# A change to a kernel

A Trainium2 kernel in Tile. Each change is traced through the code before it is run; then its result is given, and at the end why.

## The inputs

The reference program's inputs, by name, type and shape:

~~~text
x: float32 [4, 1024, 256]
ctx_1024: float32 [4, 64, 256]
L0_attn_W_qkv: float32 [256, 768]
L0_attn_b_qkv: float32 [768]
L0_attn_W_out: float32 [256, 256]
L0_attn_b_out: float32 [256]
L0_xattn_Wq: float32 [256, 256]
L0_xattn_bq: float32 [256]
L0_xattn_Wk: float32 [256, 256]
L0_xattn_bk: float32 [256]
L0_xattn_Wv: float32 [256, 256]
L0_xattn_bv: float32 [256]
L0_xattn_Wo: float32 [256, 256]
L0_xattn_bo: float32 [256]
L0_ffn_W_fc: float32 [1024, 256]
L0_ffn_ln_w: float32 [1024]
L0_ffn_ln_b: float32 [1024]
L0_ffn_W_proj: float32 [256, 1024]
~~~

## The kernel

This version passes the check below. Parts that the changes do not touch are left out, as marked.

~~~python
from collections import deque
from contextlib import ExitStack
import concourse.bass as bass
import concourse.tile as tile
from concourse import mybir
from concourse.masks import make_identity
from concourse._compat import with_exitstack
F32 = mybir.dt.float32
F32R = mybir.dt.float32r
DRAM = bass.MemoryType.DRAM
AF = mybir.ActivationFunctionType
ALU = mybir.AluOpType
AX = mybir.AxisListType
PSUM = bass.MemoryType.PSUM
B, S, E = 4, 1024, 256
H, D = 16, 16
SK = 64
HID = 1024
P = 128
NT = S // P
NG = 4
NU = B * NG
LN_EPS = 1e-5
GAMMA_EPS = 1e-6
@with_exitstack
def decoder_layer(ctx, tc, a, out):
    nc = tc.nc
    const = ctx.enter_context(tc.tile_pool(name="const", bufs=1))
    main_stack = ExitStack()
    main = main_stack.enter_context(tc.tile_pool(name="main", bufs=1))
    ordered = tc.keep_in_program_order
    def matmul(*args, **kwargs):
        ordered(nc.tensor.matmul(*args, **kwargs))
    def transpose(*args):
        ordered(nc.tensor.transpose(*args))
    def dma(**kwargs):
        ordered(nc.sync.dma_start(**kwargs))
    x_view = a["x"].rearrange("(t p) d -> p t d", p=P)
    x_of = {}
    x_slots = [const.tile([P, NT, E], F32, name=f"x{i}") for i in range(3)]
    def load_x(b, n=1, view=x_view, slot=None):
        step = NT // n
        x_of[b] = x_slots[b % 3 if slot is None else slot]
        for i in range(n):
            sl = slice(i * step, (i + 1) * step)
            dma(
                out=x_of[b][:, sl, :], in_=view[:, b * NT + i * step : b * NT + (i + 1) * step, :]
            )
    def xs(t, n=1):
        return x_of[t // NT][:, t % NT : t % NT + n, :]
    def load_w(name, cols, late=False):
        t = const.tile([P, E // P, cols], F32, name=name)
        issue = dma if late else nc.scalar.dma_start
        issue(out=t, in_=a[name].rearrange("(c p) f -> p c f", p=P))
        return t
    def load_columns(name, cols):
        t = const.tile([P, cols], F32, name=name)
        dma(out=t, in_=a[name])
        return t
    def load_row(name, cols=E):
        t = const.tile([P, cols], F32, name=name)
        nc.gpsimd.dma_start(out=t, in_=a[name].partition_broadcast(P))
        return t
    load_x(0, 4)
    wqk = []
    for name in ("wq", "wk"):
        wide = main.tile([P, E // P, H, 32], F32, tag="q", name=f"{name}_in", bufs=4)
        dma(out=wide, in_=a[name].rearrange("(c p) (h e) -> p c h e", p=P, e=32))
        t = const.tile([P, E // P, H, D], F32, name=name)
# ... lines 70 to 73 left out
    for name in ("bq", "bk"):
        t = const.tile([P, 2], F32, name=f"{name}_c")
# ... lines 76 to 83 left out
    bo = load_row("bo")
    xbv = load_row("xbv")
    xbo = load_row("xbo")
    ident = const.tile([P, P], F32, name="ident")
    make_identity(nc, ident)
    eps_t = const.tile([P, 1], F32, name="eps_t")
    nc.vector.memset(eps_t, LN_EPS)
    kx = const.tile([P, 2, B, 4, SK], F32, name="kx")
    vx = const.tile([P, B, H // 2, 2, 32], F32, name="vx")
# ... lines 93 to 95 left out
    mv3 = const.tile([P, B * NT, 2], F32, name="mv3")
    rs3 = const.tile([P, B * NT], F32, name="rs3")
    kept_stack = ctx.enter_context(ExitStack())
    kept_pool = kept_stack.enter_context(tc.tile_pool(name="kept", bufs=1, space=DRAM))
    x_kept = kept_pool.tile([B * S, E], F32, name="x_kept").rearrange("(t p) d -> p t d", p=P)
    post_stack = ctx.enter_context(ExitStack())
    post_pool = post_stack.enter_context(tc.tile_pool(name="post", bufs=1, side="right"))
    nm_x = post_pool.tile([P, NT // 2, 2, 32, 2], F32, name="nm_x")
    nc.gpsimd.memset(nm_x, 0.0)
    own = post_pool.tile([P, 4], F32, name="own")
    sel_x = post_pool.tile([P, 8, SK], F32R, name="sel_x")
    nm_s = main.tile([P, 4, 2, 32, 2], F32, name="nm_s")
    nc.gpsimd.memset(nm_s, 0.0)
    dram = main_stack.enter_context(tc.tile_pool(name="dram", bufs=1, space=DRAM))
    VW = H * 17 + 16
    v_sb = []
    for i in range(3):
        t = (const if i else main).tile([P, NT, VW], F32, tag=f"v_sb{i}", name=f"v_sb{i}")
# ... lines 114 to 117 left out
    def open_psum(tag, bufs, cols):
        pool = psum_stack.enter_context(tc.tile_pool(name=f"ps_{tag}_{len(ps)}", bufs=bufs, space=PSUM))
        ps[tag] = lambda: pool.tile(cols, F32, tag=tag, name=f"ps_{tag}")
    open_psum("acc", 1, [P, 512])
    NB = 7
    ring_pool = psum_stack.enter_context(tc.tile_pool(name="ps_ring", bufs=1, space=PSUM))
    ring = ring_pool.tile([P, NB, 512], F32, name="ps_ring")
    ring_at = [0]
    def ring_bank():
        i = ring_at[0]
        ring_at[0] = (i + 1) % NB
        return ring[:, i, :]
    ps["ring"] = ring_bank
    state = {"split": False, "banks": "ring"}
    def bank():
        return ps[state["banks"]]()
    def two_banks():
        i = ring_at[0] if state["banks"] == "ring" else NB
        pair = [bank() for _ in range(2)]
        if i + 1 < NB:
            return pair, [(slice(0, 2), ring[:, i : i + 2, :])]
        return pair, [
            (slice(n, n + 1), one.rearrange("p (o f) -> p o f", o=1)) for n, one in enumerate(pair)
        ]
    def product(out, terms, start=True, stop=True):
        n = len(terms)
        strips = [slice(32 * j, 32 * j + 32) for j in range(4)] if state["split"] else [slice(0, P)]
        for i, (lhsT, rhs) in enumerate(terms):
            for r in strips:
                matmul(
                    out[r, :], lhsT=lhsT[:, r], rhs=rhs, start=start and i == 0,
                    stop=stop and i == n - 1,
                )
    def turned(blocks, heads=False):
        n = len(blocks)
        sides = 2 if state["split"] else 1
        w = P // sides
        if state["split"]:
            banks, views = two_banks()
        else:
            banks = [bank()]
            views = [(slice(0, 1), banks[0].rearrange("p (o f) -> p o f", o=1))]
        for i, block in enumerate(blocks):
            for r, pt in enumerate(banks):
                side = slice(w * r, w * r + w)
                to = pt[:, i * w : (i + 1) * w]
                if heads and sides == 2:
                    to = pt.rearrange("p (j t e) -> p t j e", j=2, e=32)[:, i, :, :]
                transpose(to, block[side, :], ident[side, side])
        if heads:
            h = NG // sides
            split = "p r (j t e) -> p (r j) t e" if sides == 2 else "p r (t j e) -> p (r j) t e"
            return sides, [
                (slice(h * r.start, h * r.stop), v.rearrange(split, j=h, e=32)[:, :, 0:n, :])
                for r, v in views
            ]
        return sides, [
            (r, v[:, :, 0 : n * w].rearrange("p r (b i) -> p r b i", i=w)) for r, v in views
        ]
    def turned_tokens(copy, dst, src, n, whole=False):
        step = min(n, 4) if state["split"] else 2
        for k0 in range(0, n, step):
            sides, views = turned([src(c, k0 + k) for c in range(2) for k in range(step)])
            if whole and step == n:
                place = dst.rearrange("p c (k r i) -> p r (c k) i", r=sides, i=P // sides)
                for r, v in views:
                    copy(place[:, r, :, :], v)
                continue
            place = dst[:, :, k0 * P : (k0 + step) * P].rearrange(
                "p c (k r i) -> p r c k i", r=sides, i=P // sides
            )
            for r, v in views:
                for n_r in range(r.start, r.stop):
                    copy(
                        place[:, n_r, :, :, :],
                        v[:, n_r - r.start, :, :].rearrange("p (c k) i -> p c k i", c=2),
                    )
    def ln_stats(pool, mv, blocks):
        for i, t in blocks:
            st = pool.tile([P, 6], F32, tag="bn", name="bn", bufs=3)
            nc.vector.bn_stats(out=st, in_=xs(t)[:, 0, :])
            nc.vector.bn_aggr(out=mv[:, i, :], in_=st)
    def ln_rstd(pool, rs, mv):
        n = mv.shape[1]
        sd = pool.tile([P, n], F32, tag="sd", name="sd", bufs=2)
        nc.scalar.activation(sd, mv[:, :, 1], AF.Sqrt, bias=eps_t[:, 0:1])
        nc.vector.reciprocal(out=rs, in_=sd)
    def ln_normalised(pool, mv, rs, i, t, n):
        xn = pool.tile([P, n, E], F32, tag="xn", name="xn", bufs=2)
        if state["split"]:
            nmr = pool.tile([P, n], F32, tag="nmr", name="nmr", bufs=2)
            nc.vector.scalar_tensor_tensor(
                nmr, mv[:, i : i + n, 0], -1.0, rs[:, i : i + n], ALU.mult, ALU.mult
            )
            for k in range(n):
                nc.scalar.activation(
                    xn[:, k, :], xs(t + k)[:, 0, :], AF.Identity, bias=nmr[:, k : k + 1],
                    scale=rs[:, i + k : i + k + 1],
                )
            return xn
        for k in range(n):
            nc.vector.tensor_scalar(
                xn[:, k, :], xs(t + k)[:, 0, :], mv[:, i + k, 0:1], rs[:, i + k : i + k + 1],
                ALU.subtract, ALU.mult,
            )
        return xn
    def ln_transposed(dst, xn, whole=False):
        turned_tokens(
            nc.scalar.copy, dst, lambda c, k: xn[:, k, c * P : (c + 1) * P], xn.shape[1], whole
        )
    def ln_transposed_parts(dst, xn):
        def copy(to, v):
            nc.scalar.copy(to, v)
            nc.vector.tensor_tensor(
                dst[1].rearrange("p c (k r i) -> p r c k i", r=1, i=P)[:, 0, :, :, :], v,
                to.bitcast(F32), ALU.subtract,
            )
        turned_tokens(copy, dst[0], lambda c, k: xn[:, k, c * P : (c + 1) * P], 2)
    def add_row(t, row, n=2):
        for t in range(t, t + n, 2):
            nc.gpsimd.tensor_tensor(
                xs(t, 2), xs(t, 2),
                row.rearrange("p (o d) -> p o d", o=1).to_broadcast([P, 2, E]), ALU.add,
            )
    def head_proj(dst, w, bias, g, src, cols):
        pq = bank()[:, 0 : cols.stop - cols.start]
        product(pq, [(w[:, c, g * P : (g + 1) * P], src[:, c, cols]) for c in range(2)])
        nc.scalar.activation(dst[:, cols], pq, AF.Identity, bias=bias[:, g : g + 1])
    def normalised(dst, acc_sb):
        sides, views = turned([acc_sb[:, n * P : (n + 1) * P] for n in range(4)], heads=True)
        for heads, v in views:
            n = heads.stop - heads.start
            r = post_pool.tile([P, n, 4, 1], F32, tag="r", name="r", bufs=3)
            nc.vector.reciprocal(out=r, in_=v[:, :, :, 0:1])
            nc.vector.tensor_tensor(
                dst.rearrange("p t j e -> p j t e")[:, heads, :, :], v[:, :, :, 1 : 1 + D],
                r.to_broadcast([P, n, 4, D]), ALU.mult,
            )
    def transposed_blocks(src, n):
        t = post_pool.tile([P, 2, n * P], F32, tag="ao", name="ao")
        turned_tokens(nc.scalar.copy, t, src, n, whole=True)
        return t
    def out_proj(ao, k, n, w, t):
        py = bank()
        for i in range(n):
            cols = slice((k + i) * P, (k + i + 1) * P)
            product(py[:, i * E : (i + 1) * E], [(ao[:, c, cols], w[:, c, :]) for c in range(2)])
        nc.vector.tensor_tensor(
            xs(t, n), xs(t, n), py[:, 0 : n * E].rearrange("p (n d) -> p n d", n=n), ALU.add
        )
    xnT_of, qk_of, split_of, m_of, pieces_of = {}, {}, {}, {}, {}
    def ln1(b):
        mv = main.tile([P, NT, 2], F32, tag="mv1", name="mv1", bufs=2)
        rs = main.tile([P, NT], F32, tag="rs1", name="rs1", bufs=2)
        xnT_of[b] = xnT = main.tile([P, 2, S], F32, tag="xnT", name="xnT")
# ... lines 273 to 284 left out
    def project(b, c):
        split_of[b, c] = [
            dram.tile([2, P, S], F32, tag=f"kept_{name}", name=f"kept_{name}", bufs=6) for name in "qk"
        ]
        first = (b, c) == (0, 0)
        for side, half in ((0, 0), (1, 0), (1, 1), (0, 1)):
            w, bias = (wq, wk)[side], bqk[("bq", "bk")[side]][:, c : c + 1]
            hl = main.tile([P, 2, 512], F32, tag="exp" if first and half else "hl", name="hl", bufs=4 if first and half else 2)
            width = 256 if state["split"] else 512
            for i0 in range(0, 512, width):
# ... lines 295 to 300 left out
                nc.scalar.activation(hl[:, 0, part].bitcast(F32R), pq, AF.Identity, bias=bias)
                nc.vector.scalar_tensor_tensor(
                    hl[:, 1, part], pq, bias, hl[:, 0, part], ALU.add, ALU.subtract
                )
            cols = slice(half * 512, (half + 1) * 512)
# ... lines 306 to 308 left out
    def fetch(u):
# ... lines 310 to 312 left out
        for pair in range(2):
            q = main.tile([P, S], F32R, tag="q", name="q", bufs=4)
            k = main.tile([P, S], F32R, tag="k", name="k", bufs=4)
            pairs.append((q, k))
            kept_q, kept_k = split_of[b, g // 2]
            f0 = 64 * (g % 2) + 32 * pair
            def parts(t, kept, order, n, cols, issue, f0=f0):
                for i, part in enumerate(order):
                    r, f = 64 * n + 16 * i, f0 + 16 * n
                    issue(out=t[r : r + 16, cols].bitcast(F32), in_=kept[part, f : f + 16, cols])
# ... lines 323 to 337 left out
    def values(b):
        for i in range(NT):
            yield "cols+"
            pv = bank()[:, 0:E]
            tokens = slice(i * P, (i + 1) * P)
            product(pv, [(xnT_of[b][:, c, tokens], wv[:, c, :]) for c in range(2)])
            nc.scalar.copy(
                v_sb[b % 3][:, i, 0 : H * 17].rearrange("p (h e) -> p h e", e=17)[:, :, 1:17],
                pv.rearrange("p (h e) -> p h e", h=H),
            )
    def maxima(u):
        mx = main.tile([P, NT, NG, 2], F32, tag="mx", name="mx", bufs=2)
        m_of[u] = []
        for half in range(2):
            order = [(t, pair) for t in range(half * 4, half * 4 + 4) for pair in range(2)]
            if u == 0 and half == 0:
                order.sort(key=lambda at: at[1])
            for t, pair in order:
                q, k = qk_of[u][pair]
                for kh in range(2):
                    sides, views = two_banks()
                    for n, pm in enumerate(sides):
                        r = slice(64 * n, 64 * n + 64)
                        matmul(
                            pm, lhsT=q[r, t * P : (t + 1) * P],
                            rhs=k[r, kh * 512 : (kh + 1) * 512], start=True, stop=True,
                        )
                    for n, v in views:
                        nc.vector.tensor_reduce(
                            mx[:, t, 2 * pair + n.start : 2 * pair + n.stop, kh], v, AX.X, ALU.max
                        )
                    if kh == 1 and (t, pair) == order[-1]:
                        turning.append(turn_maxima(u, mx[:, half * 4 : half * 4 + 4, :, :]))
                    yield
    def turn_maxima(u, mx):
        nm = main.tile([P, 4, NG], F32, tag="nm", name="nm", bufs=2)
        nc.vector.tensor_reduce(nm, mx, AX.X, ALU.max, negate=True)
        by_side = nm.rearrange("p t (a n) -> p t n a", a=2)
        dst = nm_s[:, :, :, 0:2, :]
        nc.vector.tensor_copy(dst[:, :, :, :, 0].bitcast(F32R), by_side)
        nc.vector.tensor_tensor(dst[:, :, :, :, 1], by_side, dst[:, :, :, :, 0], ALU.subtract)
        yield
        sides, views = turned(
            [nm_s[:, n, :, :, :].rearrange("p n a l -> p (n a l)") for n in range(4)]
        )
        mT = main.tile([P, 512], F32R, tag="mT", name="mT", bufs=3)
        for r, v in views:
            nc.scalar.copy(mT.rearrange("p (k r i) -> p r k i", r=sides, k=4)[:, r, :, :], v)
        m_of[u].append(mT)
    def by_head(dst, name, tag):
        wide = post_pool.tile([P, 2, 512], F32, tag=tag, name=f"{name}_in")
        dma(out=wide, in_=a[name].rearrange("(c p) f -> p c f", p=P))
        for i in range(2):
            heads = wide[:, i, :].rearrange("p (c q s n e) -> p c s q n e", c=2, q=2, s=2, n=2)
            for c in range(2):
                for s in range(2):
                    nc.gpsimd.tensor_copy(
                        dst[:, i, 128 * c + 64 * s : 128 * c + 64 * s + 64].rearrange(
                            "p (q n e) -> p q n e", q=2, n=2
                        ),
                        heads[:, c, s, :, :, 1 : 1 + D],
                    )
    def head_columns(name):
        t = const.tile([P, 2], F32, name=name)
        src = a[name].rearrange("(s n e) (c q) -> s q n e c", s=2, n=2, q=2)
        for s in range(2):
            for q in range(2):
                r = 64 * s + 32 * q
                dma(out=t[r : r + 32, :], in_=src[s, q, :, 1 : 1 + D, :])
        return t
    def context():
        yield "free"
        wk_x = post_pool.tile([P, 2, 256], F32, tag="ao", name="xwk")
        by_head(wk_x, "xwk", "q2")
        yield "free"
        tmp = post_pool.tile([P, 4, NG * NG * D], F32, tag="attx", name="ctx_in")
# ... lines 414 to 416 left out
        nc.vector.tensor_reduce(own, ident.rearrange("p (s j i) -> p j s i", s=2, j=4), AX.XY, ALU.add)
        one = post_pool.tile([P, 32], F32, tag="one", name="one")
        nc.vector.tensor_reduce(one, ident.rearrange("p (s h l) -> p h s l", s=2, l=2), AX.XY, ALU.add)
        nc.vector.tensor_copy(
            sel_x, one[:, 0:8].rearrange("p (h o) -> p h o", o=1).to_broadcast([P, 8, SK])
        )
        for c in range(2):
# ... lines 424 to 428 left out
            for j in range(4):
                nc.vector.tensor_scalar(
# ... lines 431 to 433 left out
        for b in range(B):
# ... lines 435 to 443 left out
            for n in range(2):
                r = slice(64 * n, 64 * n + 64)
                nc.vector.tensor_tensor(
# ... lines 447 to 450 left out
    def value_bias():
        yield "free"
        wide = main.tile([P, 2, P], F32, tag="hl", name="bv_wide", bufs=2)
        nc.gpsimd.tensor_copy(
            wide, late["bv"].rearrange("p (c o) -> p c o", o=1).to_broadcast([P, 2, P])
        )
        yield "cols"
        pt = bank()[:, 0:E]
        product(pt, [(wide[:, c, :], late["wo"][:, c, :]) for c in range(2)])
        nc.vector.scalar_tensor_tensor(bo, pt, 1.0 / 16.0, bo, ALU.mult, ALU.add)
    att_of = {}
    def post(b):
# ... lines 463 to 465 left out
        add_row(t0, bo, NT)
        def projected(src, w, first, n):
            for i in range(0, n, 4):
                yield "rows+" if i else "rows"
                ao = transposed_blocks(lambda c, k: src(c, i + k), 4)
                m = 1 if state["split"] else 2
                for k in range(0, 4, m):
                    yield "cols+" if k else "cols"
                    out_proj(ao, k, m, w, first + i + k)
# ... lines 475 to 477 left out
        mv = post_pool.tile([P, NT, 2], F32, tag="mv2", name="mv2")
        rs = post_pool.tile([P, NT], F32, tag="rs2", name="rs2")
# ... lines 480 to 484 left out
        for half in range(2):
            h0 = half * 4
            xnT = post_pool.tile([P, 2, 512], F32, tag="xn2T", name="xn2T")
# ... lines 488 to 492 left out
            q2 = post_pool.tile([P, 2, 512], F32, tag="q2", name="q2")
# ... lines 494 to 498 left out
            nm = post_pool.tile([P, 4, 2, 8], F32, tag="nm2", name="nm2")
            for t in range(4):
# ... lines 501 to 509 left out
                for s, v in views:
                    nc.vector.tensor_reduce(
                        nm[:, t, s, :], v.rearrange("p s (h k) -> p s h k", k=SK), AX.X, ALU.max,
                        negate=True,
                    )
            yield "free"
            dst = nm_x[:, :, :, 0:8, :]
            nc.vector.tensor_copy(dst[:, :, :, :, 0].bitcast(F32R), nm)
            nc.vector.tensor_tensor(dst[:, :, :, :, 1], nm, dst[:, :, :, :, 0], ALU.subtract)
# ... lines 519 to 522 left out
            mT = post_pool.tile([P, 512], F32R, tag="mTx", name="mTx")
            for r, v in views:
                nc.scalar.copy(mT.rearrange("p (k r i) -> p r k i", r=sides, k=4)[:, r, :, :], v)
            att = post_pool.tile([P, 4, NG, NG * D], F32, tag="attx", name="attx")
            before = None
            for g in range(NG):
# ... lines 529 to 543 left out
                ex = post_pool.tile([P, 2, 512], F32, tag="xn2T", name="ex")
                for p, v in views:
                    nc.scalar.activation(ex[:, p, :], v, AF.Exp, scale=0.25)
# ... lines 547 to 556 left out
                oT = post_pool.tile([P, 512], F32, tag="oT", name="oT", bufs=2)
                nc.scalar.copy(oT, pa)
# ... lines 559 to 573 left out
    class Line:
        def __init__(self):
            self.work, self.end, self.credit, self.tag, self.slot = deque(), 0, 0.0, None, -2
        def add(self, gen, pieces):
            self.work.append([gen, pieces])
            if len(self.work) == 1:
                self.advance()
        def advance(self):
            while self.work:
                self.tag = next(self.work[0][0], None)
                if self.tag is not None:
                    return
                self.work.popleft()
        def grow(self, now):
            left = sum(max(pieces, 1) for _, pieces in self.work)
            self.credit = min(self.credit + left / max(self.end - now, 1), 3.0) if left else 0.0
        def step(self, free=0.0):
            if "free" not in self.tag or free:
                self.credit -= 1.0
                self.work[0][1] -= 1
            self.advance()
        def flush(self):
            while self.work:
                self.step()
            self.credit = 0.0
# ... lines 599 to 620 left out
    yrow = const.tile([P, E], F32, name="yrow")
    def ternary(name, *shape):
        yield "free"
        w = const.tile([P, *shape], F32R, tag=f"v_sb{1 + len(ternaries)}", name=f"{name}_3")
        ternaries.append(w)
        flat = main.tile([P, 2 * HID], F32, tag="xnT", name="raw")
# ... lines 627 to 631 left out
        parts = [slice(i, i + 512) for i in range(0, n, 512)]
        part = main.tile([P, len(parts)], F32, tag="part", name="part")
        for i, cols in enumerate(parts):
            yield "free"
            nc.vector.tensor_reduce(
                part[:, i : i + 1], flat[:, cols], AX.X, ALU.add, apply_absolute_value=True
            )
        ones = main.tile([P, P], F32, tag="rs1", name="ones", bufs=2)
        nc.vector.memset(ones, 1.0)
        yield "cols"
        pt = bank()
        product(pt[:, 0 : len(parts)], [(ones, part)])
        thr = main.tile([P, 2], F32, tag="thr", name="thr")
        nc.vector.tensor_reduce(thr[:, 0:1], pt[:, 0 : len(parts)], AX.X, ALU.add)
        nc.vector.tensor_scalar(thr[:, 0:1], thr[:, 0:1], 1.0 / (P * n), GAMMA_EPS, ALU.mult, ALU.add)
        nc.vector.tensor_scalar(thr[:, 1:2], thr[:, 0:1], -0.5, None, ALU.mult)
        nc.vector.tensor_scalar(thr[:, 0:1], thr[:, 0:1], 0.5, None, ALU.mult)
        for cols in parts:
            yield "free"
            neg = main.tile([P, 512], F32, tag="hl", name="neg", bufs=2)
            nc.vector.tensor_scalar(neg, flat[:, cols], thr[:, 1:2], None, ALU.is_lt)
            nc.vector.scalar_tensor_tensor(
# ... lines 654 to 656 left out
    def bias_row():
        yield "free"
        wide = main.tile([P, HID // P, P], F32, tag="hl", name="lnb_wide", bufs=2)
        nc.gpsimd.tensor_copy(
            wide, late["lnb"].rearrange("p (c o) -> p c o", o=1).to_broadcast([P, HID // P, P])
        )
        yield "cols"
        pt = bank()
        w = ternaries[1].bitcast(F32)
        product(pt[:, 0:E], [(wide[:, c, :], w[:, c, :]) for c in range(HID // P)])
        nc.vector.tensor_copy(yrow, pt[:, 0:E])
    def run(gen):
        for _ in gen:
            pass
    late = {}
    def late_loads():
# ... lines 673 to 681 left out
        late["bv"] = const.tile([P, 2], F32, name="bv")
        dma(out=late["bv"], in_=a["bv"].rearrange("(c p) -> p c", p=P))
        late["xwq"] = const.tile([P, 2, E], F32, name="xwq")
        by_head(late["xwq"], "xwq", "xn2T")
        yield
    def weigh(u, half, kb, exps, acc):
# ... lines 688 to 696 left out
        oT = post_pool.tile([P, 512], F32, tag="oT", name="oT", bufs=2)
        nc.scalar.copy(oT, acc)
        def finish():
            pairs = att_of.setdefault(b, [])
            if g % 2 == 0 and half == 0:
                pairs.append(post_pool.tile([P, NT, 2, NG * D], F32, tag="att", name="att", bufs=3))
            dst = pairs[g // 2][:, half * 4 : half * 4 + 4, g % 2, :]
            normalised(dst.rearrange("p t (j e) -> p t j e", j=NG), oT)
            if g == NG - 1 and half == 1:
                later.add(post(b), POST)
        urgent.append(finish)
    POST = 64
    first, parts = ln1(0), project(0, 0)
# ... lines 710 to 717 left out
    sel_f = post_pool.tile([P, 2, P], F32, tag="xn", name="sel_f", bufs=2)
    nc.gpsimd.memset(sel_f, 0.0)
    sel = main.tile([P, 2, P], F32R, name="sel")
    for pair in range(2):
        for n in range(2):
            c = 64 * n + 2 * pair
            for i in range(2):
                nc.vector.tensor_tensor(
                    sel_f[:, pair, :], sel_f[:, pair, :], ident[:, c + i : c + i + 1].to_broadcast([P, P]), ALU.add
                )
    nc.vector.tensor_copy(sel, sel_f)
    tops = (u for u in range(NU) for _ in maxima(u))
    turning = deque()
    def top():
        next(tops, None)
        if turning and turning[-1] not in begun:
            next(turning[-1])
            begun[turning[-1]] = slots[0]
# ... lines 736 to 746 left out
    pending, acc = None, None
    def scores(u, half, kb, pair):
        q, k = qk_of[u][pair]
        pe, views = two_banks()
        sides = [(n, slice(64 * n, 64 * n + 64)) for n in range(2)]
# ... lines 752 to 760 left out
        ex = main.tile([P, 2, 512], F32, tag="exp", name="exp", bufs=4)
        for n, v in views:
            nc.scalar.activation(ex[:, n, :], v, AF.Exp)
# ... lines 764 to 790 left out
        for step in range(2 * NT):
# ... lines 792 to 831 left out
    open_psum("wide", 2, [P, 2, 512])
    open_psum("misc", 4, [P, 512])
    state.update(split=False, banks="misc")
    assert len(later.work) == 1
    last = later.work.popleft()[0]
    load_x(1, view=x_kept, slot=2)
    wfc, wproj = ternaries
    ffn = ctx.enter_context(tc.tile_pool(name="ffn", bufs=1))
    out_view = out.rearrange("(t p) d -> p t d", p=P)
    h_of = {}
    NH = NT // 2
    def widen(i):
        t0 = i * NH
        xh = ffn.tile([P, 2, NH * P], F32R, tag="xh", name="xh", bufs=2)
        xl = ffn.tile([P, 2, NH * P], F32R, tag="xl", name="xl", bufs=2)
# ... lines 847 to 853 left out
        h = ffn.tile([P, NH, HID], F32, tag="h", name="h", bufs=2)
        mv = ffn.tile([P, NH, 2], F32, tag="mvh", name="mvh", bufs=2)
        rs = ffn.tile([P, NH], F32, tag="rsh", name="rsh", bufs=2)
        h_of[i] = h
        for t in range(NH):
# ... lines 859 to 867 left out
            nc.scalar.activation(h[:, t, :], ph.rearrange("p a f -> p (a f)"), AF.Gelu)
            st = ffn.tile([P, 2, 6], F32, tag="bnh", name="bnh", bufs=3)
            for half in range(2):
                nc.vector.bn_stats(out=st[:, half, :], in_=h[:, t, half * 512 : (half + 1) * 512])
            nc.vector.bn_aggr(out=mv[:, t, :], in_=st)
        yield "Sqrt"
        ln_rstd(ffn, rs, mv)
        nmr = ffn.tile([P, NH], F32, tag="nmr", name="nmr", bufs=2)
        nc.vector.scalar_tensor_tensor(nmr, mv[:, :, 0], -1.0, rs, ALU.mult, ALU.mult)
        for t in range(0, NH, 2):
            yield ""
            nc.vector.tensor_scalar(
                h[:, t, :], h[:, t, :], mv[:, t, 0:1], rs[:, t : t + 1], ALU.subtract, ALU.mult
            )
            nc.scalar.activation(
# ... lines 883 to 885 left out
    def narrow(i):
        h = h_of.pop(i)
        t0 = i * NH
        py = ps["wide"]()
        parts = []
        for c in range(HID // P + 2):
            if c < HID // P:
# ... lines 893 to 895 left out
                hT = ffn.tile([P, 512], F32R, tag="hT", name="hT", bufs=4)
                hl = ffn.tile([P, 512], F32R, tag="hl", name="hl", bufs=4)
                w = late["lnw"][:, c : c + 1]
                nc.scalar.activation(hT, pt, AF.Copy, scale=w)
                nc.vector.scalar_tensor_tensor(hl, pt, w, hT.bitcast(F32), ALU.mult, ALU.subtract)
# ... lines 901 to 911 left out
        for n in range(2):
            rows = xs(t0 + 2 * n, 2)
            nc.vector.tensor_tensor(
# ... lines 915 to 919 left out
    class Source:
        def __init__(self, gen, start, places):
            self.gen, self.tag, self.places = gen, "", [start + at for at in places]
        def step(self):
            self.tag = next(self.gen, None)
            self.places.pop(0)
        def __bool__(self):
            return self.tag is not None
    WIDE, NARROW = (-6, -4, 0, 1, 3, 7, 8, 10, 12), (2, 4, 5, 6, 9, 11, 13, 14, 15)
# ... lines 929 to 957 left out
def _padded_heads(np, w, first=0.0):
    out = np.zeros((*w.shape[:-1], H, 32), w.dtype)
    out[..., 1 : 1 + D] = w.reshape(*w.shape[:-1], H, D)
    out[..., 0] = first
    return out.reshape(*w.shape[:-1], H * 32)
def kernel(**inputs):
# ... lines 964 to 968 left out
    def by_group(v, first=0.0):
        return _padded_heads(np, v, first).reshape(NG, P).T
# ... lines 971 to 995 left out
    arrays, args = {}, {}
    for name, v in laid.items():
        v = np.ascontiguousarray(v)
        arrays[f"in_{name}"] = v
        args[name] = nc.dram_tensor(f"in_{name}", v.shape, mybir.dt.from_np(v.dtype), kind="ExternalInput").ap()
    out = nc.dram_tensor("out_0", (B * S, E), F32, kind="ExternalOutput").ap()
# ... lines 1002 to 1006 left out
~~~

## The check

Each version is built for the chip and then run in the instruction-level simulator with its race detector on. The run must end, and the outputs must be finite and agree with the reference within bounds. A version can fail by a data race, a semaphore race, a deadlock, NaN or inf, wrong values, a read of memory that it has not written, or a refusal by the build. The simulator fills memory that was never written with NaN and refuses most reads of bytes that still belong to an earlier tile. Tile gives a tile its slot at its first write; tiles of one tag take their slots in the order in which the code first writes them, while other ready work may be reordered; a deadlock over slots is found when the kernel is built. The race detector takes semaphore waits and drains, with what follows from them, as order. Queue order serves between TensorE's matmuls and transposes, except in the row-tile case below; on another engine it does not order a compute instruction's write after an earlier compute instruction's read, whatever the distance. It also counts as data races, when nothing orders them, two engines on one PSUM bank and 32-partition quadrant, reads included; two matmuls from different row tiles of one tiling mode into one bank and quadrant; and two Pool instructions in which different Q7 cores both read or both write the same 16 partitions, the cores being counted from each operand's start partition. A wait on an engine's compute instruction covers its earlier compute instructions. Most reads of SBUF or PSUM bytes last written under another tensor's name are refused, padding included.

## Change 1, to the kernel above

~~~diff
--- before.py
+++ after.py
@@ -29,10 +29,33 @@
     main_stack = ExitStack()
     main = main_stack.enter_context(tc.tile_pool(name="main", bufs=1))
     ordered = tc.keep_in_program_order
+    NB = 7
+    rings = []
+    spans = [(i, i + n) for n in (1, 2) for i in range(NB + 1 - n)]
+    def by_bank(ins, *operands):
+        for ring in rings:
+            for ap in operands:
+                if not isinstance(ap, bass.AP) or ap.tensor is not ring:
+                    continue
+                at = ap.offset % (NB * 512)
+                last = at + sum(step * (count - 1) for step, count in ap.ap[1:])
+                mine = at // 512, last // 512 + 1
+                for span in spans:
+                    if span[1] <= mine[0] or mine[1] <= span[0]:
+                        tc.add_to_no_dep_group(f"not_{span}", ins.ins)
+                tc.declare_no_dep(ins.ins, group=f"not_{mine}", reason="other banks")
+        return ins
+    class Engine:
+        def __init__(self, engine):
+            self.engine = engine
+        def __getattr__(self, name):
+            make = getattr(self.engine, name)
+            return lambda *args, **kwargs: by_bank(make(*args, **kwargs), *args, *kwargs.values())
+    vector, scalar, tensor = (Engine(engine) for engine in (nc.vector, nc.scalar, nc.tensor))
     def matmul(*args, **kwargs):
-        ordered(nc.tensor.matmul(*args, **kwargs))
+        ordered(tensor.matmul(*args, **kwargs))
     def transpose(*args):
-        ordered(nc.tensor.transpose(*args))
+        ordered(tensor.transpose(*args))
     def dma(**kwargs):
         ordered(nc.sync.dma_start(**kwargs))
     x_view = a["x"].rearrange("(t p) d -> p t d", p=P)
@@ -87,7 +110,7 @@
     ident = const.tile([P, P], F32, name="ident")
     make_identity(nc, ident)
     eps_t = const.tile([P, 1], F32, name="eps_t")
-    nc.vector.memset(eps_t, LN_EPS)
+    vector.memset(eps_t, LN_EPS)
     kx = const.tile([P, 2, B, 4, SK], F32, name="kx")
     vx = const.tile([P, B, H // 2, 2, 32], F32, name="vx")
     nc.gpsimd.memset(vx, 0.0)
@@ -119,9 +142,9 @@
         pool = psum_stack.enter_context(tc.tile_pool(name=f"ps_{tag}_{len(ps)}", bufs=bufs, space=PSUM))
         ps[tag] = lambda: pool.tile(cols, F32, tag=tag, name=f"ps_{tag}")
     open_psum("acc", 1, [P, 512])
-    NB = 7
     ring_pool = psum_stack.enter_context(tc.tile_pool(name="ps_ring", bufs=1, space=PSUM))
     ring = ring_pool.tile([P, NB, 512], F32, name="ps_ring")
+    rings.append(ring[:, 0, :].tensor)
     ring_at = [0]
     def ring_bank():
         i = ring_at[0]
@@ -195,40 +218,40 @@
     def ln_stats(pool, mv, blocks):
         for i, t in blocks:
             st = pool.tile([P, 6], F32, tag="bn", name="bn", bufs=3)
-            nc.vector.bn_stats(out=st, in_=xs(t)[:, 0, :])
-            nc.vector.bn_aggr(out=mv[:, i, :], in_=st)
+            vector.bn_stats(out=st, in_=xs(t)[:, 0, :])
+            vector.bn_aggr(out=mv[:, i, :], in_=st)
     def ln_rstd(pool, rs, mv):
         n = mv.shape[1]
         sd = pool.tile([P, n], F32, tag="sd", name="sd", bufs=2)
-        nc.scalar.activation(sd, mv[:, :, 1], AF.Sqrt, bias=eps_t[:, 0:1])
-        nc.vector.reciprocal(out=rs, in_=sd)
+        scalar.activation(sd, mv[:, :, 1], AF.Sqrt, bias=eps_t[:, 0:1])
+        vector.reciprocal(out=rs, in_=sd)
     def ln_normalised(pool, mv, rs, i, t, n):
         xn = pool.tile([P, n, E], F32, tag="xn", name="xn", bufs=2)
         if state["split"]:
             nmr = pool.tile([P, n], F32, tag="nmr", name="nmr", bufs=2)
-            nc.vector.scalar_tensor_tensor(
+            vector.scalar_tensor_tensor(
                 nmr, mv[:, i : i + n, 0], -1.0, rs[:, i : i + n], ALU.mult, ALU.mult
             )
             for k in range(n):
-                nc.scalar.activation(
+                scalar.activation(
                     xn[:, k, :], xs(t + k)[:, 0, :], AF.Identity, bias=nmr[:, k : k + 1],
                     scale=rs[:, i + k : i + k + 1],
                 )
             return xn
         for k in range(n):
-            nc.vector.tensor_scalar(
+            vector.tensor_scalar(
                 xn[:, k, :], xs(t + k)[:, 0, :], mv[:, i + k, 0:1], rs[:, i + k : i + k + 1],
                 ALU.subtract, ALU.mult,
             )
         return xn
     def ln_transposed(dst, xn, whole=False):
         turned_tokens(
-            nc.scalar.copy, dst, lambda c, k: xn[:, k, c * P : (c + 1) * P], xn.shape[1], whole
+            scalar.copy, dst, lambda c, k: xn[:, k, c * P : (c + 1) * P], xn.shape[1], whole
         )
     def ln_transposed_parts(dst, xn):
         def copy(to, v):
-            nc.scalar.copy(to, v)
-            nc.vector.tensor_tensor(
+            scalar.copy(to, v)
+            vector.tensor_tensor(
                 dst[1].rearrange("p c (k r i) -> p r c k i", r=1, i=P)[:, 0, :, :, :], v,
                 to.bitcast(F32), ALU.subtract,
             )
@@ -242,27 +265,27 @@
     def head_proj(dst, w, bias, g, src, cols):
         pq = bank()[:, 0 : cols.stop - cols.start]
         product(pq, [(w[:, c, g * P : (g + 1) * P], src[:, c, cols]) for c in range(2)])
-        nc.scalar.activation(dst[:, cols], pq, AF.Identity, bias=bias[:, g : g + 1])
+        scalar.activation(dst[:, cols], pq, AF.Identity, bias=bias[:, g : g + 1])
     def normalised(dst, acc_sb):
         sides, views = turned([acc_sb[:, n * P : (n + 1) * P] for n in range(4)], heads=True)
         for heads, v in views:
             n = heads.stop - heads.start
             r = post_pool.tile([P, n, 4, 1], F32, tag="r", name="r", bufs=3)
-            nc.vector.reciprocal(out=r, in_=v[:, :, :, 0:1])
-            nc.vector.tensor_tensor(
+            vector.reciprocal(out=r, in_=v[:, :, :, 0:1])
+            vector.tensor_tensor(
                 dst.rearrange("p t j e -> p j t e")[:, heads, :, :], v[:, :, :, 1 : 1 + D],
                 r.to_broadcast([P, n, 4, D]), ALU.mult,
             )
     def transposed_blocks(src, n):
         t = post_pool.tile([P, 2, n * P], F32, tag="ao", name="ao")
-        turned_tokens(nc.scalar.copy, t, src, n, whole=True)
+        turned_tokens(scalar.copy, t, src, n, whole=True)
         return t
     def out_proj(ao, k, n, w, t):
         py = bank()
         for i in range(n):
             cols = slice((k + i) * P, (k + i + 1) * P)
             product(py[:, i * E : (i + 1) * E], [(ao[:, c, cols], w[:, c, :]) for c in range(2)])
-        nc.vector.tensor_tensor(
+        vector.tensor_tensor(
             xs(t, n), xs(t, n), py[:, 0 : n * E].rearrange("p (n d) -> p n d", n=n), ALU.add
         )
     xnT_of, qk_of, split_of, m_of, pieces_of = {}, {}, {}, {}, {}
@@ -298,8 +321,8 @@
                 product(
                     pq, [(w[:, i, c * P : (c + 1) * P], xnT_of[b][:, i, cols]) for i in range(2)]
                 )
-                nc.scalar.activation(hl[:, 0, part].bitcast(F32R), pq, AF.Identity, bias=bias)
-                nc.vector.scalar_tensor_tensor(
+                scalar.activation(hl[:, 0, part].bitcast(F32R), pq, AF.Identity, bias=bias)
+                vector.scalar_tensor_tensor(
                     hl[:, 1, part], pq, bias, hl[:, 0, part], ALU.add, ALU.subtract
                 )
             cols = slice(half * 512, (half + 1) * 512)
@@ -341,7 +364,7 @@
             pv = bank()[:, 0:E]
             tokens = slice(i * P, (i + 1) * P)
             product(pv, [(xnT_of[b][:, c, tokens], wv[:, c, :]) for c in range(2)])
-            nc.scalar.copy(
+            scalar.copy(
                 v_sb[b % 3][:, i, 0 : H * 17].rearrange("p (h e) -> p h e", e=17)[:, :, 1:17],
                 pv.rearrange("p (h e) -> p h e", h=H),
             )
@@ -363,7 +386,7 @@
                             rhs=k[r, kh * 512 : (kh + 1) * 512], start=True, stop=True,
                         )
                     for n, v in views:
-                        nc.vector.tensor_reduce(
+                        vector.tensor_reduce(
                             mx[:, t, 2 * pair + n.start : 2 * pair + n.stop, kh], v, AX.X, ALU.max
                         )
                     if kh == 1 and (t, pair) == order[-1]:
@@ -371,18 +394,18 @@
                     yield
     def turn_maxima(u, mx):
         nm = main.tile([P, 4, NG], F32, tag="nm", name="nm", bufs=2)
-        nc.vector.tensor_reduce(nm, mx, AX.X, ALU.max, negate=True)
+        vector.tensor_reduce(nm, mx, AX.X, ALU.max, negate=True)
         by_side = nm.rearrange("p t (a n) -> p t n a", a=2)
         dst = nm_s[:, :, :, 0:2, :]
-        nc.vector.tensor_copy(dst[:, :, :, :, 0].bitcast(F32R), by_side)
-        nc.vector.tensor_tensor(dst[:, :, :, :, 1], by_side, dst[:, :, :, :, 0], ALU.subtract)
+        vector.tensor_copy(dst[:, :, :, :, 0].bitcast(F32R), by_side)
+        vector.tensor_tensor(dst[:, :, :, :, 1], by_side, dst[:, :, :, :, 0], ALU.subtract)
         yield
         sides, views = turned(
             [nm_s[:, n, :, :, :].rearrange("p n a l -> p (n a l)") for n in range(4)]
         )
         mT = main.tile([P, 512], F32R, tag="mT", name="mT", bufs=3)
         for r, v in views:
-            nc.scalar.copy(mT.rearrange("p (k r i) -> p r k i", r=sides, k=4)[:, r, :, :], v)
+            scalar.copy(mT.rearrange("p (k r i) -> p r k i", r=sides, k=4)[:, r, :, :], v)
         m_of[u].append(mT)
     def by_head(dst, name, tag):
         wide = post_pool.tile([P, 2, 512], F32, tag=tag, name=f"{name}_in")
@@ -414,10 +437,10 @@
         wv_x, cT = tmp[:, 0:2, :], tmp[:, 2:4, :]
         for t, name in ((wv_x, "xwv"), (cT, "ctx")):
             dma(out=t, in_=a[name].rearrange("(c p) f -> p c f", p=P))
-        nc.vector.tensor_reduce(own, ident.rearrange("p (s j i) -> p j s i", s=2, j=4), AX.XY, ALU.add)
+        vector.tensor_reduce(own, ident.rearrange("p (s j i) -> p j s i", s=2, j=4), AX.XY, ALU.add)
         one = post_pool.tile([P, 32], F32, tag="one", name="one")
-        nc.vector.tensor_reduce(one, ident.rearrange("p (s h l) -> p h s l", s=2, l=2), AX.XY, ALU.add)
-        nc.vector.tensor_copy(
+        vector.tensor_reduce(one, ident.rearrange("p (s h l) -> p h s l", s=2, l=2), AX.XY, ALU.add)
+        vector.tensor_copy(
             sel_x, one[:, 0:8].rearrange("p (h o) -> p h o", o=1).to_broadcast([P, 8, SK])
         )
         for c in range(2):
@@ -427,7 +450,7 @@
                 pk[:, 0 : B * SK], [(wk_x[:, i, c * P : (c + 1) * P], cT[:, i, :]) for i in range(2)]
             )
             for j in range(4):
-                nc.vector.tensor_scalar(
+                vector.tensor_scalar(
                     kx[:, c, :, j, :], pk[:, 0 : B * SK].rearrange("p (b k) -> p b k", b=B),
                     late["xbk"][:, c : c + 1], own[:, j : j + 1], ALU.add, ALU.mult,
                 )
@@ -443,7 +466,7 @@
                     )
             for n in range(2):
                 r = slice(64 * n, 64 * n + 64)
-                nc.vector.tensor_tensor(
+                vector.tensor_tensor(
                     vx[r, b, :, n, 1 : 1 + D],
                     pv[r, 0:E].rearrange("p (h n e) -> p h n e", n=2, e=D)[:, :, n, :],
                     xbv[r, :].rearrange("p (h n e) -> p h n e", n=2, e=D)[:, :, n, :], ALU.add,
@@ -457,7 +480,7 @@
         yield "cols"
         pt = bank()[:, 0:E]
         product(pt, [(wide[:, c, :], late["wo"][:, c, :]) for c in range(2)])
-        nc.vector.scalar_tensor_tensor(bo, pt, 1.0 / 16.0, bo, ALU.mult, ALU.add)
+        vector.scalar_tensor_tensor(bo, pt, 1.0 / 16.0, bo, ALU.mult, ALU.add)
     att_of = {}
     def post(b):
         t0 = b * NT
@@ -508,21 +531,21 @@
                             rhs=kx[r, c, b, :, :].rearrange("p j k -> p (j k)"), start=True, stop=True,
                         )
                 for s, v in views:
-                    nc.vector.tensor_reduce(
+                    vector.tensor_reduce(
                         nm[:, t, s, :], v.rearrange("p s (h k) -> p s h k", k=SK), AX.X, ALU.max,
                         negate=True,
                     )
             yield "free"
             dst = nm_x[:, :, :, 0:8, :]
-            nc.vector.tensor_copy(dst[:, :, :, :, 0].bitcast(F32R), nm)
-            nc.vector.tensor_tensor(dst[:, :, :, :, 1], nm, dst[:, :, :, :, 0], ALU.subtract)
+            vector.tensor_copy(dst[:, :, :, :, 0].bitcast(F32R), nm)
+            vector.tensor_tensor(dst[:, :, :, :, 1], nm, dst[:, :, :, :, 0], ALU.subtract)
             yield "rows"
             sides, views = turned(
                 [nm_x[:, t, :, :, :].rearrange("p s h l -> p (s h l)") for t in range(4)]
             )
             mT = post_pool.tile([P, 512], F32R, tag="mTx", name="mTx")
             for r, v in views:
-                nc.scalar.copy(mT.rearrange("p (k r i) -> p r k i", r=sides, k=4)[:, r, :, :], v)
+                scalar.copy(mT.rearrange("p (k r i) -> p r k i", r=sides, k=4)[:, r, :, :], v)
             att = post_pool.tile([P, 4, NG, NG * D], F32, tag="attx", name="attx")
             before = None
             for g in range(NG):
@@ -543,7 +566,7 @@
                 yield "free Exp"
                 ex = post_pool.tile([P, 2, 512], F32, tag="xn2T", name="ex")
                 for p, v in views:
-                    nc.scalar.activation(ex[:, p, :], v, AF.Exp, scale=0.25)
+                    scalar.activation(ex[:, p, :], v, AF.Exp, scale=0.25)
                 if before is not None:
                     yield "rows"
                     normalised(*before)
@@ -555,7 +578,7 @@
                         rhs=ex[:, j // 2, :], start=True, stop=True,
                     )
                 oT = post_pool.tile([P, 512], F32, tag="oT", name="oT", bufs=2)
-                nc.scalar.copy(oT, pa)
+                scalar.copy(oT, pa)
                 before = att[:, :, g, :].rearrange("p t (j e) -> p t j e", j=NG), oT
             yield "rows"
             normalised(*before)
@@ -633,24 +656,24 @@
         part = main.tile([P, len(parts)], F32, tag="part", name="part")
         for i, cols in enumerate(parts):
             yield "free"
-            nc.vector.tensor_reduce(
+            vector.tensor_reduce(
                 part[:, i : i + 1], flat[:, cols], AX.X, ALU.add, apply_absolute_value=True
             )
         ones = main.tile([P, P], F32, tag="rs1", name="ones", bufs=2)
-        nc.vector.memset(ones, 1.0)
+        vector.memset(ones, 1.0)
         yield "cols"
         pt = bank()
         product(pt[:, 0 : len(parts)], [(ones, part)])
         thr = main.tile([P, 2], F32, tag="thr", name="thr")
-        nc.vector.tensor_reduce(thr[:, 0:1], pt[:, 0 : len(parts)], AX.X, ALU.add)
-        nc.vector.tensor_scalar(thr[:, 0:1], thr[:, 0:1], 1.0 / (P * n), GAMMA_EPS, ALU.mult, ALU.add)
-        nc.vector.tensor_scalar(thr[:, 1:2], thr[:, 0:1], -0.5, None, ALU.mult)
-        nc.vector.tensor_scalar(thr[:, 0:1], thr[:, 0:1], 0.5, None, ALU.mult)
+        vector.tensor_reduce(thr[:, 0:1], pt[:, 0 : len(parts)], AX.X, ALU.add)
+        vector.tensor_scalar(thr[:, 0:1], thr[:, 0:1], 1.0 / (P * n), GAMMA_EPS, ALU.mult, ALU.add)
+        vector.tensor_scalar(thr[:, 1:2], thr[:, 0:1], -0.5, None, ALU.mult)
+        vector.tensor_scalar(thr[:, 0:1], thr[:, 0:1], 0.5, None, ALU.mult)
         for cols in parts:
             yield "free"
             neg = main.tile([P, 512], F32, tag="hl", name="neg", bufs=2)
-            nc.vector.tensor_scalar(neg, flat[:, cols], thr[:, 1:2], None, ALU.is_lt)
-            nc.vector.scalar_tensor_tensor(
+            vector.tensor_scalar(neg, flat[:, cols], thr[:, 1:2], None, ALU.is_lt)
+            vector.scalar_tensor_tensor(
                 w.rearrange("p c f -> p (c f)")[:, cols], flat[:, cols], thr[:, 0:1], neg,
                 ALU.is_gt, ALU.subtract,
             )
@@ -664,7 +687,7 @@
         pt = bank()
         w = ternaries[1].bitcast(F32)
         product(pt[:, 0:E], [(wide[:, c, :], w[:, c, :]) for c in range(HID // P)])
-        nc.vector.tensor_copy(yrow, pt[:, 0:E])
+        vector.tensor_copy(yrow, pt[:, 0:E])
     def run(gen):
         for _ in gen:
             pass
@@ -695,7 +718,7 @@
         if kb < NT - 1:
             return
         oT = post_pool.tile([P, 512], F32, tag="oT", name="oT", bufs=2)
-        nc.scalar.copy(oT, acc)
+        scalar.copy(oT, acc)
         def finish():
             pairs = att_of.setdefault(b, [])
             if g % 2 == 0 and half == 0:
@@ -722,10 +745,10 @@
         for n in range(2):
             c = 64 * n + 2 * pair
             for i in range(2):
-                nc.vector.tensor_tensor(
+                vector.tensor_tensor(
                     sel_f[:, pair, :], sel_f[:, pair, :], ident[:, c + i : c + i + 1].to_broadcast([P, P]), ALU.add
                 )
-    nc.vector.tensor_copy(sel, sel_f)
+    vector.tensor_copy(sel, sel_f)
     tops = (u for u in range(NU) for _ in maxima(u))
     turning = deque()
     def top():
@@ -760,7 +783,7 @@
             )
         ex = main.tile([P, 2, 512], F32, tag="exp", name="exp", bufs=4)
         for n, v in views:
-            nc.scalar.activation(ex[:, n, :], v, AF.Exp)
+            scalar.activation(ex[:, n, :], v, AF.Exp)
         return ex
     for u in range(NU):
         b, g = divmod(u, NG)
@@ -829,6 +852,7 @@
         urgent.popleft()()
     psum_stack.close()
     main_stack.close()
+    rings.clear()
     open_psum("wide", 2, [P, 2, 512])
     open_psum("misc", 4, [P, 512])
     state.update(split=False, banks="misc")
@@ -865,21 +889,21 @@
                         ph[:, half, :], lhsT=(xl, xh)[part][:, c, t * P : (t + 1) * P],
                         rhs=wfc[:, c, half * 512 : (half + 1) * 512], start=k == 0, stop=k == 3,
                     )
-            nc.scalar.activation(h[:, t, :], ph.rearrange("p a f -> p (a f)"), AF.Gelu)
+            scalar.activation(h[:, t, :], ph.rearrange("p a f -> p (a f)"), AF.Gelu)
             st = ffn.tile([P, 2, 6], F32, tag="bnh", name="bnh", bufs=3)
             for half in range(2):
-                nc.vector.bn_stats(out=st[:, half, :], in_=h[:, t, half * 512 : (half + 1) * 512])
-            nc.vector.bn_aggr(out=mv[:, t, :], in_=st)
+                vector.bn_stats(out=st[:, half, :], in_=h[:, t, half * 512 : (half + 1) * 512])
+            vector.bn_aggr(out=mv[:, t, :], in_=st)
         yield "Sqrt"
         ln_rstd(ffn, rs, mv)
         nmr = ffn.tile([P, NH], F32, tag="nmr", name="nmr", bufs=2)
-        nc.vector.scalar_tensor_tensor(nmr, mv[:, :, 0], -1.0, rs, ALU.mult, ALU.mult)
+        vector.scalar_tensor_tensor(nmr, mv[:, :, 0], -1.0, rs, ALU.mult, ALU.mult)
         for t in range(0, NH, 2):
             yield ""
-            nc.vector.tensor_scalar(
+            vector.tensor_scalar(
                 h[:, t, :], h[:, t, :], mv[:, t, 0:1], rs[:, t : t + 1], ALU.subtract, ALU.mult
             )
-            nc.scalar.activation(
+            scalar.activation(
                 h[:, t + 1, :], h[:, t + 1, :], AF.Identity, bias=nmr[:, t + 1 : t + 2],
                 scale=rs[:, t + 1 : t + 2],
             )
@@ -896,8 +920,8 @@
                 hT = ffn.tile([P, 512], F32R, tag="hT", name="hT", bufs=4)
                 hl = ffn.tile([P, 512], F32R, tag="hl", name="hl", bufs=4)
                 w = late["lnw"][:, c : c + 1]
-                nc.scalar.activation(hT, pt, AF.Copy, scale=w)
-                nc.vector.scalar_tensor_tensor(hl, pt, w, hT.bitcast(F32), ALU.mult, ALU.subtract)
+                scalar.activation(hT, pt, AF.Copy, scale=w)
+                vector.scalar_tensor_tensor(hl, pt, w, hT.bitcast(F32), ALU.mult, ALU.subtract)
                 parts.append((hl, hT))
             if c >= 2:
                 for k, part in enumerate(parts[c - 2]):
@@ -911,7 +935,7 @@
                 yield ""
         for n in range(2):
             rows = xs(t0 + 2 * n, 2)
-            nc.vector.tensor_tensor(
+            vector.tensor_tensor(
                 rows, rows, py[:, n, :].rearrange("p (n d) -> p n d", n=2), ALU.add
             )
             dma(out=out_view[:, t0 + 2 * n : t0 + 2 * n + 2, :], in_=rows)
~~~

### Trace

1. The diff, in order.
- Head hunk: `NB` moves up; `rings`, `spans`, `by_bank`, class `Engine`, and wrappers `vector`, `scalar`, `tensor` are added; `matmul` and `transpose` go through `tensor`.
- PSUM hunk: the old `NB = 7` goes; `rings.append(ring[:, 0, :].tensor)` registers the ring tile (7 banks).
- Hunks from `eps_t` to `narrow`: `nc.vector` and `nc.scalar` become the wrappers, with operands unchanged (`xnT`, `hl`, `mx`, `mT`, `ao`, `q2`, `ex`, `oT`, `h` and others).
- Tail hunk: `rings.clear()` follows `main_stack.close()`.
- No pool, tag, shape, DMA or explicit semaphore changes.

2. Do the wrappers alter an instruction? `make = getattr(self.engine, name)` calls the same builder with the same arguments and returns its instruction. Each operand keeps its engine and memory, so no legality question arises there. `ordered(tensor.matmul(...))` receives `ins`, because `by_bank` returns it. `scalar.copy` passed as a function in `ln_transposed` resolves to the lambda, which works.

3. Are the names bound in time? `NB` is set before `spans` and before `ring_pool`. `rings` is empty at `vector.memset(eps_t, LN_EPS)`, so that loop does nothing. After `rings.clear()` the closing phase adds no declarations. No space is taken, and the banks remain 1 for acc plus 7 for the ring, which is 8.

4. Is the bank arithmetic right? A ring row is 7*512 = 3584 elements, so `ap.offset % (NB * 512)` drops whole rows.
- First bank, whole: offset 0, last 511, `mine` = (0, 1).
- A two-bank read at i = 3: at 1536, last 1536+512+511 = 2559, `mine` = (3, 5).
- Last pair: i = 5, at 2560, last 3583, `mine` = (5, 7). At i = 6 `two_banks` returns two separate banks, (6, 7) and (0, 1).
- Heads view in split state, i = 3: start 96, a j step of 256 and 31 more gives 383, still one bank.
- Rows `r = 64..127` add 64*3584, which the modulus removes.

Every `mine` is one of the 7 + 6 = 13 spans.

5. Do the groups ever join two accesses to one bank? An instruction on (3, 5) enters `not_(0, 1)`, `not_(5, 6)`, `not_(5, 7)` and so on, each disjoint from banks 3 and 4. A later instruction on (4, 5) names `not_(4, 5)`. Since `span[1] <= mine[0]` is 5 <= 3 and `mine[1] <= span[0]` is 5 <= 4, both false, the (3, 5) access is not a member. Same-bank order therefore stays. The Trainium skill's PSUM page makes bank × quadrant the unit of collision, and the groups respect whole banks.

6. What does the declaration cover? `tc.declare_no_dep(ins.ins, group=f"not_{mine}", reason="other banks")` is handed an instruction and a group of instructions. Neither the tensor `ring` nor an access pattern is passed. Read as written, it says the instruction has no dependency on any group member, not merely none through the ring. Are there pairs in different banks that depend on each other through SBUF?

7. First trips, `ln_transposed` and then `project` or `values`. A transpose fills bank 0; `scalar.copy` reads bank 0, (0, 1), and writes part of `xnT`. That copy joins `not_(1, 2)`, `not_(2, 3)` and the rest. In `values`, `pv = bank()[:, 0:E]` takes some later bank j, and the product reads `xnT_of[b][:, c, tokens]` with `pv` as its ring operand. It names `not_(j, j+1)`. Whenever j is not the copy's bank, the ScalarE copy is a member, although the matmul must read the bytes the copy wrote. The four or more copies of a block spread over several banks, so some pair must differ.

8. Could another wait cover that read? The matmul into bank j still waits for the last reader of bank j, an access one turn of the ring earlier. That reader is older than the copy of `xnT` in bank 0 when the ring has not wrapped between them, so covering it does not cover the copy. `ordered` on a matmul fixes TensorE order only; the copy is on ScalarE. The race detector accepts semaphore waits and drains, and none here names the copy once the edge is waived.

9. A middle trip, `transposed_blocks` and `out_proj`, split. The transposes use banks, say, 2 and 3; one `scalar.copy` writes `ao` from both. `out_proj` takes `py = bank()`, bank 4, and reads `ao[:, c, cols]`. The producer (2, 4) is in `not_(4, 5)`. The next `transposed_blocks` reuses the single slot of tag `ao`, which adds a write-after-read hazard, though slot release has its own dependency.

10. Further cases. `head_proj` writes `q2` from one bank, and the later cross-attention score matmuls write others; the lines joining these are partly left out. `turn_maxima` copies `mT` from a ring bank, and `scores` is where it would be used, also left out. `ex` feeds `weigh`, whose `acc` is outside the ring, so that edge is untouched. In `project`, `hl[:, 0, part]` is written and read by two instructions on the same `pq`, so they are never in each other's group.

11. Does the timing of the declaration save it? `by_bank` runs after `make(...)`. If dependencies were fixed at instruction creation the declaration would be idle and the program unchanged; but scheduling is done on leaving the context, so a filter then remains possible. The printed code does not settle whether the builder narrows the waiver to shared PSUM bytes. A waiver limited that way would leave steps 7 and 9 ordered.

12. Weighing. Bank arithmetic, names and legality hold, and same-bank order is kept. The riskiest accesses are matmuls reading `xnT` and `ao` just written by ScalarE from another bank. The call names whole instructions, and no other printed line orders those pairs. The first failure expected is an unordered write and read of `xnT` in SBUF; stale or NaN contents would follow from the same fault. The open point is how narrowly the builder applies the waiver. The forecast is a data race.

Verdict before the run: it fails with a data race (chance of passing: 37 in 100).

### Result

The version failed with a data race.

~~~text
RaceCondition: Single-core race (core 0)
WRITE(xnT_138) without proper synchronization with prior op READ(xnT_138) which is PE instruction #9, but this WRITE is only synchronized with PE instructions through #4.
Prior Instruction I-172 :  PE Matmult wait:S[Pool_49]>=4 out=[dt.float32@ps_ring_134_set+1024:[[3584, 128], [1, 512]]] in=[dt.float32@xnT_138_set:[[2048, 128], [1, 512]], dt.float32@wq_70_set:[[512, 128], [1, 128]]] start_tensor_calc=True stop_tensor_calc=False tile_size=(128, 128) tile_position=(0, 0) 
Current Instruction I-163 : ACT TensorCopy wait:S[PE_49]>=4 out=[dt.float32@xnT_138_set:[[2048, 128], [1024, 2], [1, 256]]] in=[dt.float32@ps_ring_134_set:[[3584, 128], [1, 512]]]  update:S[Activation_49]++1
~~~

## Trying a fix

Steps 6 and 7 found it: ScalarE copy I-163 writes xnT_138 from bank 0, while matmul I-172 reads xnT_138 for bank 2 (offset 1024). This repair waives only pairs sharing no tensor besides the ring; `by_bank` is where every pair is declared.

~~~diff
--- before.py
+++ after.py
@@ -32,7 +32,9 @@
     NB = 7
     rings = []
-    spans = [(i, i + n) for n in (1, 2) for i in range(NB + 1 - n)]
+    seen = deque(maxlen=64)
+    groups = [0]
     def by_bank(ins, *operands):
         for ring in rings:
+            banks = []
             for ap in operands:
                 if not isinstance(ap, bass.AP) or ap.tensor is not ring:
@@ -40,9 +42,21 @@
                 at = ap.offset % (NB * 512)
                 last = at + sum(step * (count - 1) for step, count in ap.ap[1:])
-                mine = at // 512, last // 512 + 1
-                for span in spans:
-                    if span[1] <= mine[0] or mine[1] <= span[0]:
-                        tc.add_to_no_dep_group(f"not_{span}", ins.ins)
-                tc.declare_no_dep(ins.ins, group=f"not_{mine}", reason="other banks")
+                banks.append((at // 512, last // 512 + 1))
+            if not banks:
+                continue
+            whole = [op[(slice(None),) * len(op.shape)] for op in operands if hasattr(op, "shape")]
+            names = {ap.tensor.name for ap in whole if ap.tensor is not ring}
+            group = f"apart_{groups[0]}"
+            groups[0] += 1
+            apart = [
+                other for other, theirs, shared in seen
+                if names.isdisjoint(shared)
+                and all(t[1] <= m[0] or m[1] <= t[0] for t in theirs for m in banks)
+            ]
+            for other in apart:
+                tc.add_to_no_dep_group(group, other)
+            if apart:
+                tc.declare_no_dep(ins.ins, group=group, reason="other banks")
+            seen.append((ins.ins, banks, names))
         return ins
     class Engine:
~~~

A group now holds only earlier accesses in other banks that share no SBUF tensor with the instruction, so the copy and the matmul on xnT_138 keep their edge. Accesses beyond the last 64 keep theirs too, which is only stricter. Risks: a group filled after its members were built may be refused, a bitcast may rename a tensor, and a waiver might reach slot-release edges between different tiles. The balance leans to a pass. Chance of passing: 62 in 100.

The patched version passed the check.

The run confirms that keeping the edges of pairs sharing a tensor name ends the reported race and that late-filled groups are accepted; it was not run on a chip. It does not show that every bitcast keeps its tensor's name, or that slot-release edges are out of the waiver's reach. The patch cures the fault. It gives up waivers for pairs that only read a common tensor or touch separate parts of one, which a repair need not do, and for accesses beyond the last 64.

## Why change 1 failed

The rule is that of `declare_no_dep`, as the failing run bears out: without a narrower limit it drops the edge between two instructions, whichever tensor the edge came from. Disjoint ring banks say nothing about SBUF. Before the change Tile's own tracking held this edge.

The Trainium skill's big-picture page says that engines synchronize only through semaphores, so a chip could multiply stale `xnT` too (not run).

The trace in hindsight. Steps 6 and 7 decided it. The recount agrees: 13 spans, last element 2559 for the pair at bank 3, 383 for the heads view. The result settles step 11's doubt: the builder does not narrow the waiver to PSUM bytes, and a declaration made after `make(...)` still takes effect. Step 9's `ao` pair is the same fault elsewhere; no message names it. The patched version keeps its edge, since the copy and the matmul share that tensor's name in `names`. Step 10 leaned on left-out lines for `q2` and `mT`, and step 7 on those of `ln1`. The last reader that step 8 has the matmul wait for does not exist for the reported pair: I-172 is PE instruction #9, in the first turn of the ring.

To carry over. When a change waives dependencies between whole instructions because one shared tensor is disjoint, list every other tensor the two instructions share and check that those edges are kept.
